# A change to a kernel

A Trainium2 kernel in Tile. Each change is traced through the code before it is run; then its result is given, and at the end why.

## The inputs

From the reference program:

~~~python
kernel_name = 'mk_seq_preln_d1_jaxref_r4_e22d92'
~~~

The reference program's inputs, by name, type and shape:

~~~text
L0_attn_x: float32 [4, 2048, 256]
L0_attn_mask: int32 [4, 512]
L0_attn_Wq: float32 [256, 256]
L0_attn_bq: float32 [256]
L0_attn_Wk: float32 [256, 256]
L0_attn_bk: float32 [256]
L0_attn_Wv: float32 [256, 256]
L0_attn_bv: float32 [256]
L0_attn_Wo: float32 [256, 256]
L0_attn_bo: float32 [256]
L0_ffn_router_w: float32 [8, 256]
L0_ffn_w1: float32 [8, 512, 256]
L0_ffn_b1: float32 [8, 512]
L0_ffn_w2: float32 [8, 256, 512]
L0_ffn_b2: float32 [8, 256]
~~~

## The kernel

This version passes the check below. Parts that the changes do not touch are left out, as marked.

~~~python
from contextlib import ExitStack
import concourse.bass as bass
import concourse.tile as tile
from concourse import mybir
from concourse.bass import ds, ts
from concourse.masks import make_identity, make_upper_triangular
from concourse._compat import with_exitstack
F32 = mybir.dt.float32
I32 = mybir.dt.int32
U32 = mybir.dt.uint32
AF = mybir.ActivationFunctionType
ALU = mybir.AluOpType
AX = mybir.AxisListType
P = 128
HEADS = 16
HD = 16
# ... lines 17 to 19 left out
def kernel_body(
    ctx: ExitStack,
    tc: tile.TileContext,
    x: bass.AP,
    wq: bass.AP,
    wk: bass.AP,
    wv: bass.AP,
    wo: bass.AP,
    bq: bass.AP,
    bk: bass.AP,
    bv: bass.AP,
    bo: bass.AP,
    rw: bass.AP,
    w1: bass.AP,
    b1: bass.AP,
    w2: bass.AP,
    b2: bass.AP,
    out: bass.AP,
):
    nc = tc.nc
    B, S, D = x.shape
    E, _, F = w1.shape
    TB = 512
    NT = TB // P
    NCC = D // P
    NFC = F // P
    NB = S // TB
    NG = 4
    HH = HEADS // 2
# ... lines 49 to 71 stand in the diff
    grp = ctx.enter_context(tc.tile_pool(name="grp", bufs=2))
    moe = ctx.enter_context(tc.tile_pool(name="moe", bufs=2))
    small = ctx.enter_context(tc.tile_pool(name="small", bufs=2))
    dram = ctx.enter_context(tc.tile_pool(name="dram", bufs=1, space=bass.MemoryType.DRAM))
    psum = ctx.enter_context(tc.tile_pool(name="psum", bufs=7, space=bass.MemoryType.PSUM))
    ps_s = ctx.enter_context(tc.tile_pool(name="ps_s", bufs=1, space=bass.MemoryType.PSUM))
    ctx.enter_context(
        tc.manual_schedule(engines={mybir.EngineType.SP})
    )
    def bank(shape, name):
        return psum.tile(shape, F32, tag="ps", name=name)
    blocks = [(b, i * TB) for b in range(B) for i in range(NB)]
    def load_x(n: int):
        b, s0 = blocks[n]
        xt = att.tile([P, NT, D], F32, tag="x", bufs=4, name=f"x_{n}")
        nc.scalar.dma_start(xt, x[b, s0 : s0 + TB, :].rearrange("(t p) d -> p t d", p=P))
        return xt
    xs = {0: load_x(0)}
    def load_square(w, name):
        t = wpool.tile([P, NCC, D], F32, tag=name, name=name)
# ... lines 92 to 97 left out
    bq_sb = const.tile([P, NCC], F32, tag="bq", name="bq_sb")
    nc.scalar.dma_start(bq_sb, bq)
    bk_sb = const.tile([P, NCC], F32, tag="bk", name="bk_sb")
    nc.scalar.dma_start(bk_sb, bk)
    bv_bc = const.tile([P, D], F32, tag="bv", name="bv_bc")
    nc.scalar.dma_start(bv_bc, bv.partition_broadcast(P))
    bo_bc = const.tile([P, D], F32, tag="bo", name="bo_bc")
    nc.scalar.dma_start(bo_bc, bo.partition_broadcast(P))
    rw_sb = const.tile([P, NCC, W], F32, tag="rw", name="rw_sb")
    nc.vector.memset(rw_sb, 0.0)
    nc.scalar.dma_start(rw_sb[:, :, 0:E], rw.rearrange("(cc p) e -> p cc e", p=P))
    b1_sb = const.tile([P, E * NFC], F32, tag="b1", name="b1_sb")
    nc.scalar.dma_start(b1_sb, b1)
    ident = const.tile([P, P], F32, tag="ident", name="ident")
    make_identity(nc, ident)
    causal = const.tile([P, P], F32, tag="causal", name="causal")
    make_upper_triangular(nc, causal)
    ones = const.tile([P, P], F32, tag="ones", name="ones")
    nc.vector.memset(ones, 1.0)
    before = const.tile([P, P], F32, tag="before", name="before")
    nc.vector.tensor_tensor(before, causal, ident, ALU.subtract)
    own = const.tile([P, HH, HD], F32, tag="own", name="own")
    nc.gpsimd.memset(own, 1.0)
    nc.gpsimd.affine_select(
        out=own, in_=own, compare_op=ALU.is_ge, fill=0.0, base=0,
        pattern=[[-HD, HH], [0, HD]], channel_multiplier=1,
    )
    nc.gpsimd.affine_select(
        out=own, in_=own, compare_op=ALU.is_ge, fill=0.0, base=HD - 1,
        pattern=[[HD, HH], [0, HD]], channel_multiplier=-1,
    )
    heads = const.tile([P, NCC, W], F32, tag="heads", name="heads")
    nc.vector.memset(heads, 0.0)
    for m in range(NCC):
        nc.vector.tensor_copy(heads[:, m, m * HH : (m + 1) * HH], own[:, :, 0])
    spread = const.tile([P, NCC, HH, HD], F32, tag="spread", name="spread")
    nc.gpsimd.memset(spread, 0.0)
    for t in range(NT):
        nc.gpsimd.affine_select(
            out=spread, in_=spread, compare_op=ALU.not_equal, fill=1.0, base=-W * t,
            pattern=[[-HH, NCC], [-1, HH], [0, HD]], channel_multiplier=1,
        )
    parity = const.tile([P, 2], F32, tag="parity", name="parity")
    for par in range(2):
        nc.vector.tensor_reduce(parity[:, par : par + 1], own[:, par::2, 0], AX.X, ALU.add)
# ... lines 143 to 149 stand in the diff
        allow_small_or_imprecise_dtypes=True,
    )
    vpads = []
    for i in range(2):
        vp = const.tile([P, NT, HH, 2 * W], F32, tag=f"vpad{i}", name=f"vpad_{i}")
        nc.gpsimd.memset(vp, 0.0)
        vpads.append(vp)
    neghalf = const.tile([P, NT], F32, tag="neghalf", name="neghalf")
    nc.vector.memset(neghalf, -0.5)
# ... lines 159 to 190 stand in the diff
    def apart(inst, key):
        tc.declare_no_dep(inst, group=key, reason="disjoint rows")
        tc.add_to_no_dep_group(key, inst)
# ... lines 194 to 205 stand in the diff
            for t in range(NT):
                nc.tensor.transpose(pt[:, t, :], src[:, t, ts(cc, P)], ident)
            nc.scalar.copy(dst[:, cc, :], pt.rearrange("p t i -> p (t i)"))
    def layernorm(src, dst):
        st = small.tile([P, NT, 6], F32, tag="st", name="st")
        mv = small.tile([P, NT, 2], F32, tag="mv", name="mv")
        for t in range(NT):
            nc.vector.bn_stats(st[:, t, :], src[:, t, :])
            nc.vector.bn_aggr(mv[:, t, :], st[:, t, :])
        rstd = small.tile([P, NT], F32, tag="rstd", name="rstd")
        nc.vector.tensor_scalar_add(rstd, mv[:, :, 1], LN_EPS)
        nc.gpsimd.tensor_tensor(rstd, rstd, neghalf, ALU.pow)
        shift = small.tile([P, NT], F32, tag="shift", name="shift")
        nc.vector.scalar_tensor_tensor(
            shift, mv[:, :, 0], -1.0, rstd, ALU.mult, ALU.mult
        )
        for t in range(NT):
            if t % 2:
                nc.scalar.activation(
                    dst[:, t, :], src[:, t, :], AF.Identity,
                    bias=shift[:, t : t + 1], scale=rstd[:, t : t + 1],
                )
                continue
            nc.vector.tensor_scalar(
                dst[:, t, :], src[:, t, :], mv[:, t, 0:1], rstd[:, t : t + 1],
                ALU.subtract, ALU.mult,
            )
    def elu1(ps, bias, dst):
        ex = att.tile([P, TB], F32, tag="ex", bufs=2, name="ex")
        nc.scalar.activation(ex, ps, AF.Exp, bias=bias)
        nc.scalar.activation(dst, ps, AF.Relu, bias=bias)
        nc.vector.scalar_tensor_tensor(dst, ex, 1.0, dst, ALU.min, ALU.add)
    made = {}
    zlast = [None]
    def stage_a(n: int):
        b, s0 = blocks[n]
        xt = xs.pop(n)
        if n + 1 < len(blocks):
            xs[n + 1] = load_x(n + 1)
        xn = att.tile([P, NT, D], F32, tag="xn", name=f"xn_{n}")
        layernorm(xt, xn)
        nc.gpsimd.tensor_tensor(
            xt, xt, bo_bc.unsqueeze(1).to_broadcast([P, NT, D]), ALU.add
        )
        yield
        xnT = att.tile([P, NCC, TB], F32, tag="xnT", name=f"xnT_{n}")
        transposed(xn, xnT, "xn")
        yield
        qT = att.tile([P, NCC, TB], F32, tag="qT", name=f"qT_{n}")
        kT = att.tile([P, NCC, TB], F32, tag="kT", bufs=2, name=f"kT_{n}")
        for w, bias, dst in ((wk_sb, bk_sb, kT), (wq_sb, bq_sb, qT)):
            for m in range(NCC):
                pp = bank([P, TB], "pp")
                for cc in range(NCC):
                    nc.tensor.matmul(
                        pp, w[:, cc, ts(m, P)], xnT[:, cc, :],
                        start=(cc == 0), stop=(cc == NCC - 1),
                    )
                elu1(pp, bias[:, m : m + 1], dst[:, m, :])
            yield
        z = att.tile([P, NCC, TB], F32, tag="z", name=f"z_{n}")
        carry = small.tile([P, NCC], F32, tag="carry", name=f"carry_{n}")
        for m in range(NCC):
            nc.vector.tensor_tensor_scan(
                z[:, m, :], kT[:, m, :], kT[:, m, :],
                0.0 if s0 == 0 else zlast[0][:, m : m + 1], ALU.add, ALU.bypass,
# ... lines 272 to 278 stand in the diff
            pv = bank([P, 2, D], "pv")
            for j in range(2):
                for cc in range(NCC):
                    nc.tensor.matmul(
                        pv[:, j, :], xnT[:, cc, ts(2 * t2 + j, P)], wv_sb[:, cc, :],
                        start=(cc == 0), stop=(cc == NCC - 1),
                    )
            for j in range(2):
                nc.vector.tensor_tensor(
                    vp_v[:, 2 * t2 + j],
                    pv[:, j, :].rearrange("p (q s d) -> p q s d", s=2, d=HD),
                    bv_bc.rearrange("p (q s d) -> p q s d", s=2, d=HD),
                    ALU.add,
                )
        yield
        k_tok = att.tile([P, NT, D], F32, tag="k_tok", bufs=2, name=f"k_tok_{n}")
        for t2 in range(NT // 2):
            pk = bank([P, 2, D], "pk")
            for j in range(2):
                for m in range(NCC):
                    nc.tensor.transpose(
                        pk[:, j, ts(m, P)], kT[:, m, ts(2 * t2 + j, P)], ident
                    )
            nc.scalar.copy(k_tok[:, 2 * t2 : 2 * t2 + 2, :], pk)
        yield
        pd = bank([P, P], "pd")
        for m in range(NCC):
            for t in range(NT):
                nc.tensor.matmul(
                    pd[W * t : W * t + W, :], heads[:, m, :], z[:, m, ts(t, P)],
# ... lines 309 to 311 left out
        rden = small.tile([P, P], F32, tag="rden", name="rden")
        nc.vector.tensor_scalar_add(rden, pd, DEN_EPS)
        nc.vector.reciprocal(rden, rden)
        yield
        qs = att.tile([P, NCC, TB], F32, tag="qs", bufs=2, name=f"qs_{n}")
        prs = [bank([P, NCC, P], f"pr_{t}") for t in range(NT)]
        for m in range(NCC):
            for t in range(NT):
                part = slice(W * t, W * t + W)
                nc.tensor.matmul(
                    prs[t][:, m, :], spread[part, m], rden[part, :], start=True, stop=True,
                    tile_position=(W * t, 0),
                )
        for t in range(NT):
            nc.vector.tensor_tensor(
                qs[:, :, ts(t, P)], qT[:, :, ts(t, P)], prs[t], ALU.mult
            )
        made[n] = (xt, kT, qs, k_tok, vp, vp_v)
        yield
    summed = {}
    sstate = [None]
    def stage_b(n: int):
        b, s0 = blocks[n]
        xt, kT, qs, k_tok, vp, vp_v = made.pop(n)
        vT = att.tile([P, NCC, TB], F32, tag="vT", bufs=2, name=f"vT_{n}")
        if s0 == 0:
            st = small.tile([P, NCC, 2, HD], F32, tag="S", bufs=2, name=f"S_{n}")
            nc.vector.memset(st, 0.0)
# ... lines 340 to 351 stand in the diff
                for g in range(NG):
                    part = slice(W * g, W * g + W)
                    nc.tensor.matmul(
                        sc[g][:, m, :, :], kT[part, m, ts(c, P)], qM[part, m, :, :],
                        start=True, stop=True,
                    )
            for g in range(NG):
                nc.vector.tensor_tensor(
                    at[:, g].rearrange("p m r i -> p (m r) i"),
                    sc[g].rearrange("p m r i -> p (m r) i"),
                    causal.unsqueeze(1).to_broadcast([P, NCC * 2, P]),
                    ALU.mult,
                )
            return at
        at = scores(0)
        yield
        for c in range(NT):
            nxt = scores(c + 1) if c + 1 < NT else None
            yield
            st = sstate[0]
            pn = bank([P, NCC, P], "pn")
            for m in range(NCC):
                for g in range(NG):
                    part = slice(W * g, W * g + W)
                    nc.tensor.matmul(
                        pn[part, m, :], st[part, m], qs[part, m, ts(c, P)],
# ... lines 378 to 380 left out
            for m in range(NCC):
                for par in range(2):
                    for g in range(NG):
                        nc.tensor.matmul(
                            pn[W * g : W * g + W, m, :],
                            vp[:, c, NG * m + g, W * par : W * par + W],
                            at[:, g, m, par, :],
                            start=False, stop=(par == 1), skip_group_check=True,
                            tile_position=(0, W * g),
                        )
            nc.scalar.copy(vT[:, :, ts(c, P)], pn)
            if s0 + (c + 1) * P < S:
                for m in range(NCC):
                    for g in range(NG):
                        nc.tensor.matmul(
                            state_ps[W * g : W * g + W, m],
                            k_tok[:, c, P * m + W * g : P * m + W * g + W],
                            vp_v[:, c, NG * m + g],
                            start=(s0 == 0 and c == 0 and m == 0), stop=True,
                            skip_group_check=True, tile_position=(0, W * g),
                        )
                st = small.tile([P, NCC, 2, HD], F32, tag="S", bufs=2, name=f"S_{n}_{c}")
                nc.vector.tensor_tensor(
                    st, state_ps, own2.unsqueeze(1).to_broadcast([P, NCC, 2, HD]), ALU.mult
                )
                sstate[0] = st
# ... lines 407 to 419 stand in the diff
            px = bank([P, 2, D], "px")
            for j in range(2):
                for cc in range(NCC):
                    nc.tensor.matmul(
                        px[:, j, :], vT[:, cc, ts(2 * t2 + j, P)], wo_sb[:, cc, :],
                        start=(cc == 0), stop=(cc == NCC - 1),
                    )
            pair = slice(2 * t2, 2 * t2 + 2)
            nc.vector.tensor_tensor(x1[:, pair, :], px, xt[:, pair, :], ALU.add)
        xn2 = att.tile([P, NT, R], F32, tag="xn2", bufs=2, name=f"xn2_{n}")
        layernorm(x1, xn2[:, :, 0:D])
        yield
        xn2T = att.tile([P, NCC, TB], F32, tag="xn2T", name=f"xn2T_{n}")
        transposed(xn2, xn2T, "xn2")
        yield
        pl = bank([P, P], "pl")
        for cc in range(NCC):
            for t in range(NT):
                nc.tensor.matmul(
                    pl[W * t : W * t + W, :], rw_sb[:, cc, :], xn2T[:, cc, ts(t, P)],
                    start=(cc == 0), stop=(cc == NCC - 1), skip_group_check=True,
                    tile_position=(0, W * t),
                )
        lT = small.tile([P, P], F32, tag="lT", name="lT")
        nc.scalar.copy(lT, pl)
        plt = bank([P, NT, W], "plt")
# ... lines 446 to 462 stand in the diff
        prio_b = prio.unsqueeze(1).to_broadcast([P, NT, E])
        tops = []
        for r in range(2):
            top = small.tile([P, NT], F32, tag=f"top{r}", name="top")
            nc.vector.tensor_reduce(top, lg, AX.X, ALU.max)
            eq = small.tile([P, NT, E], F32, tag=f"eq{r}", name="eq")
            nc.vector.tensor_tensor(eq, lg, wide(top), ALU.is_equal)
            nc.vector.tensor_tensor(eq, eq, prio_b, ALU.mult)
            first = small.tile([P, NT], F32, tag=f"first{r}", name="first")
            nc.vector.tensor_reduce(first, eq, AX.X, ALU.max)
            nc.vector.tensor_tensor(sel[:, :, r, :], eq, wide(first), ALU.is_equal)
            if r == 0:
                nc.vector.scalar_tensor_tensor(
# ... lines 476 to 481 stand in the diff
        nc.tensor.matmul(
            pc[:, 0].rearrange("p m e -> p (m e)"), before, sel_f, start=True, stop=True
        )
        nc.tensor.matmul(
# ... lines 486 to 502 stand in the diff
        slot_f = small.tile([P, M], F32, tag="slot_f", name="slot_f")
# ... lines 504 to 539 stand in the diff
        )
        more = small.tile([P, E, J], F32, tag="more", bufs=1, name="more")
        nc.vector.tensor_tensor(
            more, num.unsqueeze(2).to_broadcast([P, E, J]),
            steps.unsqueeze(1).to_broadcast([P, E, J]), ALU.is_gt,
# ... lines 545 to 551 stand in the diff
        nc.vector.tensor_tensor(take, have, cum, ALU.subtract)
        nc.vector.tensor_scalar(take, take, float(N), 0.0, ALU.add, ALU.max)
        nc.vector.tensor_tensor(take, take, have, ALU.min)
# ... lines 555 to 570 stand in the diff
            hot, te.unsqueeze(2).to_broadcast([P, N, E]),
            count[:, 0:E].unsqueeze(1).to_broadcast([P, N, E]), ALU.is_equal,
        )
        prod = small.tile([P, N, E], F32, tag="prod", bufs=1, name="prod")
        nc.vector.tensor_tensor(
            prod, hot, row0.unsqueeze(1).to_broadcast([P, N, E]), ALU.mult
        )
# ... lines 578 to 629 stand in the diff
                w1t, w1[ds(state[j]["e"], 1), :, :].rearrange("o (cc p) f -> p (o cc) f", p=P)
            )
            state[j]["w1"] = w1t
        def fetch_out(j):
            e = state[j]["e"]
            w2t = moe.tile([P, NFC, D], F32, tag="w2", bufs=3, name=f"w2_{j}")
            nc.sync.dma_start(
                w2t, w2[ds(e, 1), :, :].rearrange("o (fc p) d -> p (o fc) d", p=P)
            )
            b2t = moe.tile([P, D], F32, tag="b2", bufs=3, name=f"b2_{j}")
            nc.sync.dma_start(b2t, b2[ds(e, 1), :].to_broadcast([P, D]))
            state[j]["w2"], state[j]["b2"] = w2t, b2t
        def turned(j):
# ... lines 643 to 656 stand in the diff
                    nc.tensor.transpose(pt[:, cc, a, :], xs_t[:, a, ts(cc, P)], ident)
            nc.vector.tensor_copy(
                xT.rearrange("p c s -> p (c s)"), pt.rearrange("p c a s -> p (c a s)")
            )
            state[j]["xs"] = xT
        def hidden(j):
            xT, w1t, bias = (state[j][key] for key in ("xs", "w1", "bias"))
            hT = moe.tile([P, NFC, ST], F32, tag="hT", name="hT")
            for f2 in range(NFC // 2):
                ph = bank([P, 2, ST], "ph")
                for i in range(2):
                    f = 2 * f2 + i
                    for cc in range(NCC):
                        nc.tensor.matmul(
                            ph[:, i, :], w1t[:, cc, ts(f, P)], xT[:, cc, :],
                            start=(cc == 0), stop=(cc == NCC - 1),
                        )
                for i in range(2):
                    f = 2 * f2 + i
                    nc.scalar.activation(
                        hT[:, f, :], ph[:, i, :], AF.Gelu, bias=bias[:, f : f + 1]
# ... lines 678 to 686 stand in the diff
                    nc.tensor.matmul(
# ... lines 688 to 706 stand in the diff
        for j in range(LEAD):
            fetch_rows(j)
            if j < LEAD - 1:
                fetch_in(j)
# ... lines 711 to 717 stand in the diff
            if j + 1 < J:
                turned(j + 1)
            if j + LEAD < J:
                fetch_rows(j + LEAD)
            if j + LEAD - 1 < J:
# ... lines 723 to 786 stand in the diff
            self.todo = todo
            self.it = slot_tiles(todo)
            self.steps = 0
        def step(self, n=1):
            for _ in range(n):
                if next(self.it, "end") == "end":
# ... lines 793 to 808 stand in the diff
            gens.append(stage_a(s))
        if 0 <= s - 1 < NBLK:
            gens.append(stage_b(s - 1))
        if s - 2 >= 0:
            gens.append(stage_c(s - 2))
        limit = 2 * (open_tiles - 3)
        left = max(0, limit - work.steps)
        upto = min([n + 2 for n in begins if n + 2 >= s])
        if s == NBLK + 1:
            left = max(0, left - 2 * HOLD)
        share = -(-left // (upto - s + 1))
        ran = 0
        order = 20
        i = 0
        while gens:
            for it in list(gens):
                if next(it, "end") == "end":
                    gens.remove(it)
                i += 1
                while ran < share and ran * order < i * share:
                    work.step()
                    ran += 1
        while ran < share:
# ... lines 832 to 851 stand in the diff
    import numpy as _np
    import concourse.bacc as _bacc
    import concourse.tile as _tile
    from concourse import mybir as _mybir
    from concourse.bass_utils import run_bass_kernel_spmd as _run
    g = {k: _np.asarray(v) for k, v in inputs.items()}
    host = {
        'x': g['L0_attn_x'],
        'wq': g['L0_attn_Wq'],
        'wk': g['L0_attn_Wk'],
        'wv': g['L0_attn_Wv'],
        'wo': g['L0_attn_Wo'],
        'bq': g['L0_attn_bq'].reshape(-1, 128).T,
        'bk': g['L0_attn_bk'].reshape(-1, 128).T,
        'bv': g['L0_attn_bv'],
        'bo': g['L0_attn_bo'],
        'rw': g['L0_ffn_router_w'].T,
        'w1': g['L0_ffn_w1'].transpose(0, 2, 1),
        'b1': g['L0_ffn_b1'].reshape(-1, 128).T,
        'w2': g['L0_ffn_w2'].transpose(0, 2, 1),
        'b2': g['L0_ffn_b2'],
# ... lines 873 to 875 left out
    for name, a in host.items():
        a = _np.ascontiguousarray(a)
        arrays[f"in_{name}_dram"] = a
        args.append(nc.dram_tensor(f"in_{name}_dram", a.shape, _mybir.dt.from_np(a.dtype), kind="ExternalInput").ap())
    for i, (shape, dtype) in enumerate(_OUTS):
        dt = _mybir.dt.from_np(_np.dtype(dtype))
        args.append(nc.dram_tensor(f"out_{i}_dram", shape, dt, kind="ExternalOutput").ap())
# ... lines 883 to 885 left out
    got = tuple(r.results[0][f"out_{i}_dram"] for i in range(len(_OUTS)))
    return got[0]
~~~

## The check

Each version is built for the chip and then run in the instruction-level simulator with its race detector on. The run must end, and the outputs must be finite and agree with the reference within bounds. A version can fail by a data race, a semaphore race, a deadlock, NaN or inf, wrong values, a read of memory that it has not written, or a refusal by the build. The simulator fills memory that was never written with NaN and refuses most reads of bytes that still belong to an earlier tile. Tile gives a tile its slot at its first write; tiles of one tag take their slots in the order in which the code first writes them, while other ready work may be reordered; a deadlock over slots is found when the kernel is built.

## Change 1, to the kernel above

~~~diff
--- before.py
+++ after.py
@@ -49,23 +49,17 @@
     W = 32
     ST = 256
     NS = ST // P
-    GROUPS = ((0, 12), (12, 16))
-    ROUND_ENDS = ((3, 4, 6, 8, 10, 12), (16,))
-    group_of = {n: g for g, (lo, hi) in enumerate(GROUPS) for n in range(lo, hi)}
+    ROUND_ENDS = (3, 4, 6, 8, 10, 12, 14, NB * B)
     ROUNDS = []
-    for (lo, hi), ends in zip(GROUPS, ROUND_ENDS):
-        taken, counts = 0, []
-        for n in ends:
-            rows_in = 2 * (n - lo) * TB
-            upto = max(0, -(-(rows_in - E * (ST - 1)) // ST))
-            if n == hi:
-                upto = (rows_in + E * (ST - 1)) // ST
-            counts.append(upto - taken)
-            taken = upto
-        ROUNDS.append(counts)
-    CAP = [(hi - lo) * TB for lo, hi in GROUPS]
-    CAP = [c + ST for c in CAP]
-    SPARE = [E * c for c in CAP]
+    for n in ROUND_ENDS:
+        upto = max(0, -(-(2 * n * TB - E * (ST - 1)) // ST))
+        if n == NB * B:
+            upto = (2 * n * TB + E * (ST - 1)) // ST
+        ROUNDS.append(upto - sum(ROUNDS))
+    CAP = NB * B * TB + ST
+    SPARE = E * CAP
+    NOWHERE = SPARE + ST
+    R = D + 4
     const = ctx.enter_context(tc.tile_pool(name="const", bufs=1))
     wpool = ctx.enter_context(tc.tile_pool(name="weights", bufs=1))
     att = ctx.enter_context(tc.tile_pool(name="att", bufs=1))
@@ -143,7 +137,7 @@
     prio = const.tile([P, E], F32, tag="prio", name="prio")
     for e in range(E):
         nc.vector.memset(prio[:, e : e + 1], float(E - e))
-    NK = max(max(max(r) for r in ROUNDS), max(CAP) // ST + 1) + 1
+    NK = max(max(ROUNDS), CAP // ST + 1) + 1
     count = const.tile([P, NK], F32, tag="count", name="count")
     nc.gpsimd.iota(
         count, pattern=[[1, NK]], base=0, channel_multiplier=0,
@@ -159,32 +153,32 @@
     own2 = const.tile([P, 2, HD], F32, tag="own2", name="own2")
     nc.vector.tensor_copy(own2, parity.unsqueeze(2).to_broadcast([P, 2, HD]))
     state_ps = ps_s.tile([P, NCC, 2, HD], F32, tag="state", name="state_ps")
-    R = D + 4
-    rows = [
-        dram.tile([SPARE[g] + ST, R], F32, tag=f"rows{g}", name=f"rows_{g}")
-        for g in range(len(GROUPS))
-    ]
-    NOWHERE = 2 * TB * max(hi - lo for lo, hi in GROUPS)
-    ys = [
-        dram.tile([NOWHERE + sum(ROUNDS[g]) * ST, D], F32, tag=f"ys{g}", name=f"ys_{g}")
-        for g in range(len(GROUPS))
-    ]
-    x1s = [
-        dram.tile([P, NT, D], F32, tag=f"x1d{n}", name=f"x1d_{n}") for n in range(len(blocks))
-    ]
-    zero = const.tile([P, NS, R], F32, tag="zero", name="zero")
-    nc.gpsimd.memset(zero, 0.0)
+    rows = dram.tile([NOWHERE + E * ST, R], F32, tag="rows", name="rows")
+    out_rows = out.rearrange("b s d -> (b s) d")
+    none = const.tile([P, NS, R], F32, tag="none", name="none")
+    nc.gpsimd.memset(none, 0.0)
     nc.gpsimd.iota(
-        zero[:, :, D:], pattern=[[P, NS], [0, R - D]], base=NOWHERE, channel_multiplier=1,
+        none[:, :, D], pattern=[[P, NS]], base=0, channel_multiplier=1,
         allow_small_or_imprecise_dtypes=True,
     )
-    token = const.tile([P, NT, R - D], F32, tag="token", name="token")
+    token = const.tile([P, NT], F32, tag="token", name="token")
     nc.gpsimd.iota(
-        token, pattern=[[2 * P, NT], [0, R - D]], base=0, channel_multiplier=2,
+        token, pattern=[[P, NT]], base=0, channel_multiplier=1,
         allow_small_or_imprecise_dtypes=True,
     )
-    writes = {g: [] for g in range(len(GROUPS))}
-    results = {g: [] for g in range(len(GROUPS))}
+    down = const.tile([P, NS], F32, tag="down", name="down")
+    nc.gpsimd.iota(
+        down, pattern=[[-P, NS]], base=ST - 1, channel_multiplier=-1,
+        allow_small_or_imprecise_dtypes=True,
+    )
+    nowhere = const.tile([P, NS, E], F32, tag="nowhere", name="nowhere")
+    nc.gpsimd.iota(
+        nowhere, pattern=[[P, NS], [ST, E]], base=NOWHERE, channel_multiplier=1,
+        allow_small_or_imprecise_dtypes=True,
+    )
+    writes = []
+    stored = []
+    added = [[]]
     AFTER = mybir.DependencyInfo(mybir.DependencyClass.Sync, mybir.DependencyReason.DATA)
     def ins_of(i):
         return getattr(i, "ins", i)
@@ -194,12 +188,12 @@
     def after(inst, others):
         for o in others:
             tc.add_manual_dep(inst, o.name, AFTER, reason="rows written before")
-    def zeros(dst):
-        return nc.sync.dma_start(dst.rearrange("(a p) d -> p a d", p=P), zero)
-    def clear_spare(g: int):
-        i = ins_of(zeros(rows[g][SPARE[g] : SPARE[g] + ST, :]))
-        apart(i, f"rows{g}")
-        writes[g].append(i)
+    def clear_spare():
+        i = ins_of(nc.sync.dma_start(
+            rows[SPARE : SPARE + ST, :].rearrange("(a p) d -> p a d", p=P), none
+        ))
+        apart(i, "rows")
+        writes.append(i)
     def transposed(src, dst, name):
         for cc in range(NCC):
             pt = bank([P, NT, P], f"pt_{name}")
@@ -272,7 +266,7 @@
             )
         nc.vector.tensor_copy(carry, z[:, :, TB - 1])
         zlast[0] = carry
-        nc.gpsimd.tensor_tensor(z, z, qT, ALU.mult)
+        nc.vector.tensor_tensor(z, z, qT, ALU.mult)
         vp = vpads[n % 2]
         vp_v = vp.rearrange("p t q (s d) -> p t q s d", s=4)[:, :, :, 0::3, :]
         for t2 in range(NT // 2):
@@ -340,12 +334,11 @@
             sstate[0] = st
         def scores(c):
             qM = att.tile([P, NCC, 2, P], F32, tag="qM", bufs=2, name="qM")
-            nc.gpsimd.tensor_tensor(
-                qM,
-                qs[:, :, ts(c, P)].unsqueeze(2).to_broadcast([P, NCC, 2, P]),
-                parity.unsqueeze(1).unsqueeze(3).to_broadcast([P, NCC, 2, P]),
-                ALU.mult,
-            )
+            for par in range(2):
+                nc.scalar.activation(
+                    qM[:, :, par, :], qs[:, :, ts(c, P)], AF.Copy,
+                    scale=parity[:, par : par + 1],
+                )
             at = att.tile([P, NG, NCC, 2, P], F32, tag="at", bufs=2, name="at")
             sc = [bank([P, NCC, 2, P], f"sc_{g}") for g in range(NG)]
             for m in range(NCC):
@@ -407,13 +400,45 @@
             at = nxt
             yield
         summed[n] = (xt, vT)
-    ends, wts, taken, bases = {}, {}, {}, {}
+    bases = const.tile([P, E], F32, tag="base", name="bases")
+    nc.vector.tensor_scalar_mul(bases, count[:, 0:E], float(CAP))
+    ends = const.tile([P, E, 2 * NT + 1], F32, tag="ends", name="ends")
+    nc.vector.tensor_copy(ends[:, :, 0], bases)
+    taken = const.tile([P, E], F32, tag="taken", name="taken")
+    nc.vector.memset(taken, 0.0)
     keepone = const.tile([P, E, 2 * NT + 1], F32, tag="keepone", name="keepone")
     nc.vector.memset(keepone, 1.0)
     nc.vector.memset(keepone[:, :, 0:1], 0.0)
+    padded = []
+    def no_choice(sel, at_slot, upto):
+        both = small.tile([P, NS, E], F32, tag="both", bufs=1, name="both")
+        nc.vector.tensor_tensor(both, sel[:, 0:NS, 0, :], sel[:, 0:NS, 1, :], ALU.add)
+        row = small.tile([P, NS, E], F32, tag="row", bufs=1, name="row")
+        by = at_slot.rearrange("p (t k) e -> p t k e", k=2)
+        nc.vector.tensor_tensor(row, by[:, 0:NS, 0, :], by[:, 0:NS, 1, :], ALU.add)
+        nc.vector.tensor_tensor(
+            row, row, upto[:, :, 1 : 2 * NS : 2].rearrange("p e t -> p t e"), ALU.subtract
+        )
+        nc.vector.tensor_tensor(
+            row, row, down.unsqueeze(2).to_broadcast([P, NS, E]), ALU.add
+        )
+        away = small.tile([P, NS, E], F32, tag="away", bufs=1, name="away")
+        nc.vector.tensor_tensor(away, nowhere, row, ALU.subtract)
+        nc.vector.tensor_tensor(away, away, both, ALU.mult)
+        to = small.tile([P, NS, E], U32, tag="pad_to", bufs=1, name="pad_to")
+        nc.vector.tensor_tensor(to, row, away, ALU.add)
+        for a in range(NS):
+            for e in range(E):
+                i = ins_of(nc.gpsimd.indirect_dma_start(
+                    out=rows[:, :],
+                    out_offset=bass.IndirectOffsetOnAxis(ap=to[:, a, e : e + 1], axis=0),
+                    in_=none[:, a, :], in_offset=None,
+                ))
+                apart(i, "rows")
+                padded.append(i)
+                writes.append(i)
     def stage_c(n: int):
-        g = group_of[n]
-        lo, hi = GROUPS[g]
+        b, s0 = blocks[n]
         xt, vT = summed.pop(n)
         x1 = xt
         for t2 in range(NT // 2):
@@ -446,17 +471,12 @@
         nc.tensor.transpose(plt.rearrange("p t w -> p (t w)"), lT, ident)
         lg = small.tile([P, NT, E], F32, tag="lg", name="lg")
         nc.vector.tensor_copy(lg, plt[:, :, 0:E])
-        nc.sync.dma_start(x1s[n], x1)
-        yield
-        if n == lo:
-            wts[g] = grp.tile([P, (hi - lo) * NT, 2], F32, tag="wt", name=f"wt_{g}")
-            ends[g] = grp.tile([P, E, 2 * NT + 1], F32, tag="ends", name=f"ends_{g}")
-            taken[g] = grp.tile([P, E], F32, tag="taken", name=f"taken_{g}")
-            bases[g] = grp.tile([P, E], F32, tag="base", name=f"base_{g}")
-            nc.vector.tensor_scalar_mul(bases[g], count[:, 0:E], float(CAP[g]))
-            nc.vector.tensor_copy(ends[g][:, :, 0], bases[g])
-            nc.vector.memset(taken[g], 0.0)
-        tiles = slice((n - lo) * NT, (n - lo + 1) * NT)
+        i = ins_of(nc.scalar.dma_start(
+            out[b, s0 : s0 + TB, :].rearrange("(t p) d -> p t d", p=P), x1
+        ))
+        apart(i, "out")
+        stored.append(i)
+        yield
         sel = small.tile([P, NT, 2, E], F32, tag="sel", name="sel")
         def wide(v):
             return v.unsqueeze(2).to_broadcast([P, NT, E])
@@ -476,6 +496,19 @@
                     lg, sel[:, :, 0, :], -3.0e38, lg, ALU.mult, ALU.add
                 )
             tops.append(top)
+        ed = small.tile([P, NT], F32, tag="ed", name="ed")
+        nc.vector.tensor_tensor(ed, tops[0], tops[1], ALU.subtract)
+        nc.scalar.activation(xn2[:, :, D + 2], ed, AF.Tanh, scale=0.5)
+        nc.vector.tensor_scalar(
+            xn2[:, :, D + 1], xn2[:, :, D + 2], -0.5, 0.5, ALU.mult, ALU.add
+        )
+        nc.vector.tensor_scalar_add(xn2[:, :, D], token, float(n * TB))
+        chosen = small.tile([P, NT, E], F32, tag="chosen", name="chosen")
+        nc.vector.tensor_tensor(
+            chosen, sel[:, :, 0, :],
+            count[:, 0:E].unsqueeze(1).to_broadcast([P, NT, E]), ALU.mult,
+        )
+        nc.vector.tensor_reduce(xn2[:, :, D + 3], chosen, AX.X, ALU.add)
         sel_f = sel.rearrange("p t k e -> p (t k e)")
         M = 2 * NT
         pc = bank([P, 2, M, E], "pc")
@@ -486,17 +519,19 @@
             pc[:, 1].rearrange("p m e -> p (m e)"), ones, sel_f, start=True, stop=True
         )
         nc.vector.tensor_copy(
-            ends[g][:, :, 1 : M + 1].rearrange("p e m -> p m e"), pc[:, 1]
+            ends[:, :, 1 : M + 1].rearrange("p e m -> p m e"), pc[:, 1]
         )
         upto = small.tile([P, E, M + 1], F32, tag="upto", name="upto")
         nc.vector.tensor_tensor_scan(
             upto.rearrange("p e m -> p (e m)"), keepone.rearrange("p e m -> p (e m)"),
-            ends[g].rearrange("p e m -> p (e m)"), 0.0, ALU.mult, ALU.add,
+            ends.rearrange("p e m -> p (e m)"), 0.0, ALU.mult, ALU.add,
         )
         at_slot = small.tile([P, M, E], F32, tag="at_slot", name="at_slot")
         nc.vector.tensor_tensor(
             at_slot, pc[:, 0], upto[:, :, 0:M].rearrange("p e m -> p m e"), ALU.add
         )
+        if n == 0:
+            no_choice(sel, at_slot, upto)
         nc.vector.tensor_tensor(
             at_slot, at_slot, sel.rearrange("p t k e -> p (t k) e"), ALU.mult
         )
@@ -504,36 +539,26 @@
         nc.vector.tensor_reduce(slot_f, at_slot, AX.X, ALU.add)
         slots = small.tile([P, M], U32, tag="slots", name="slots")
         nc.vector.tensor_copy(slots, slot_f)
-        nc.vector.tensor_copy(ends[g][:, :, 0], upto[:, :, M])
+        nc.vector.tensor_copy(ends[:, :, 0], upto[:, :, M])
         for k in range(2):
-            nc.gpsimd.tensor_scalar_add(
-                xn2[:, :, D:], token, float(2 * TB * (n - lo) + k)
-            )
             for t in range(NT):
                 s = ins_of(nc.gpsimd.indirect_dma_start(
-                    out=rows[g][:, :],
+                    out=rows[:, :],
                     out_offset=bass.IndirectOffsetOnAxis(
                         ap=slots[:, 2 * t + k : 2 * t + k + 1], axis=0
                     ),
                     in_=xn2[:, t, :], in_offset=None,
                 ))
-                apart(s, f"rows{g}")
-                writes[g].append(s)
-            yield
-        ed = small.tile([P, NT], F32, tag="ed", name="ed")
-        nc.vector.tensor_tensor(ed, tops[0], tops[1], ALU.subtract)
-        nc.scalar.activation(ed, ed, AF.Tanh, scale=0.5)
-        for k in range(2):
-            nc.vector.tensor_scalar(
-                wts[g][:, tiles, k], ed, 0.5 - k, 0.5, ALU.mult, ALU.add
-            )
-        yield
-    def plan(g: int, r: int):
-        N = ROUNDS[g][r]
-        last = r == len(ROUNDS[g]) - 1
+                apart(s, "rows")
+                after(s, padded)
+                writes.append(s)
+        yield
+    def plan(r: int):
+        N = ROUNDS[r]
+        last = r == len(ROUNDS) - 1
         num = small.tile([P, E], F32, tag="num", name="num")
-        nc.vector.tensor_tensor(num, ends[g][:, :, 0], bases[g], ALU.subtract)
-        J = CAP[g] // ST
+        nc.vector.tensor_tensor(num, ends[:, :, 0], bases, ALU.subtract)
+        J = CAP // ST
         steps = small.tile([P, J], F32, tag="steps", name="steps")
         nc.vector.tensor_scalar(
             steps, count[:, 0:J], float(ST), 0.0 if last else float(ST - 1), ALU.mult, ALU.add
@@ -545,7 +570,7 @@
         )
         have = small.tile([P, E], F32, tag="have", name="have")
         nc.vector.tensor_reduce(have, more, AX.X, ALU.add)
-        nc.vector.tensor_tensor(have, have, taken[g], ALU.subtract)
+        nc.vector.tensor_tensor(have, have, taken, ALU.subtract)
         cum = small.tile([P, E], F32, tag="cum", name="cum")
         nc.vector.tensor_tensor_scan(cum, have, have, 0.0, ALU.add, ALU.bypass)
         take = small.tile([P, E], F32, tag="take", name="take")
@@ -555,16 +580,16 @@
         nc.vector.tensor_tensor_scan(cum, take, take, 0.0, ALU.add, ALU.bypass)
         row0 = small.tile([P, E], F32, tag="row0", name="row0")
         nc.vector.tensor_tensor(row0, take, cum, ALU.subtract)
-        nc.vector.tensor_tensor(row0, row0, taken[g], ALU.add)
-        nc.vector.scalar_tensor_tensor(row0, row0, float(ST), bases[g], ALU.mult, ALU.add)
-        nc.vector.tensor_tensor(taken[g], taken[g], take, ALU.add)
+        nc.vector.tensor_tensor(row0, row0, taken, ALU.add)
+        nc.vector.scalar_tensor_tensor(row0, row0, float(ST), bases, ALU.mult, ALU.add)
+        nc.vector.tensor_tensor(taken, taken, take, ALU.add)
         cnt = count[:, 0:N]
         hot = small.tile([P, N, E], F32, tag="hot", bufs=1, name="hot")
         nc.vector.tensor_tensor(
             hot, cum.unsqueeze(1).to_broadcast([P, N, E]),
             cnt.unsqueeze(2).to_broadcast([P, N, E]), ALU.is_le,
         )
-        te = small.tile([P, N], F32, tag="te", name="te")
+        te = grp.tile([P, N], F32, tag="te", name=f"te_{r}")
         nc.vector.tensor_reduce(te, hot, AX.X, ALU.add)
         nc.vector.tensor_scalar_min(te, te, float(E - 1))
         nc.vector.tensor_tensor(
@@ -578,52 +603,58 @@
         off = small.tile([P, N], F32, tag="off", name="off")
         nc.vector.tensor_reduce(off, prod, AX.X, ALU.add)
         nc.vector.scalar_tensor_tensor(off, cnt, float(ST), off, ALU.mult, ALU.add)
+        behind = None
         if last:
+            nc.vector.tensor_scalar(num, num, -float(ST), 0.0, ALU.add, ALU.max)
+            nc.vector.tensor_tensor(num, num, bases, ALU.add)
+            nc.vector.tensor_tensor(
+                prod, hot, num.unsqueeze(1).to_broadcast([P, N, E]), ALU.mult
+            )
+            final = small.tile([P, N], F32, tag="final", bufs=1, name="final")
+            nc.vector.tensor_reduce(final, prod, AX.X, ALU.add)
+            nc.vector.tensor_tensor(final, off, final, ALU.min)
+            behind = grp.tile([P, N], F32, tag="behind", bufs=1, name="behind")
+            nc.vector.tensor_tensor(behind, off, final, ALU.subtract)
+            off = final
             full = small.tile([P, N], F32, tag="full", name="full")
             nc.vector.tensor_tensor(
                 full, cum[:, E - 1 : E].to_broadcast([P, N]), cnt, ALU.is_gt
             )
-            nc.vector.scalar_tensor_tensor(off, off, -float(SPARE[g]), full, ALU.add, ALU.mult)
-            nc.vector.tensor_scalar_add(off, off, float(SPARE[g]))
-        where = grp.tile([P, 2, N], I32, tag="where", name=f"where_{g}_{r}")
+            nc.vector.scalar_tensor_tensor(off, off, -float(SPARE), full, ALU.add, ALU.mult)
+            nc.vector.tensor_scalar_add(off, off, float(SPARE))
+        where = grp.tile([P, 2, N], I32, tag="where", name=f"where_{r}")
         nc.vector.tensor_copy(where[:, 0, :], te)
         nc.vector.tensor_copy(where[:, 1, :], off)
-        b1t = grp.tile([P, N, NFC], F32, tag="b1t", name=f"b1t_{g}_{r}")
+        b1t = grp.tile([P, N, NFC], F32, tag="b1t", name=f"b1t_{r}")
         b1_v = b1_sb.rearrange("p (e f) -> p f e", f=NFC)
         for f in range(NFC):
             nc.vector.tensor_tensor(
                 prod, hot, b1_v[:, f, :].unsqueeze(1).to_broadcast([P, N, E]), ALU.mult
             )
             nc.vector.tensor_reduce(b1t[:, :, f], prod, AX.X, ALU.add)
-        if last:
-            tail = grp.tile([P, E], I32, tag="tail", name=f"tail_{g}")
-            nc.vector.tensor_copy(tail, ends[g][:, :, 0])
-            for e in range(E):
-                at_row = nc.sync.value_load(
-                    tail[0:1, e : e + 1], min_val=0, max_val=SPARE[g] - ST
-                )
-                i = ins_of(zeros(rows[g][ds(at_row, ST), :]))
-                apart(i, f"rows{g}")
-                writes[g].append(i)
-        return where, b1t
+        return where, te, b1t, behind
     def slot_tiles(todo):
         plans, state = {}, {}
         def fetch_rows(j):
-            g, r, k = todo[j]
-            if (g, r) not in plans:
-                plans[g, r] = plan(g, r)
-            where, b1t = plans[g, r]
+            r, k = todo[j]
+            if r not in plans:
+                plans[r] = plan(r)
+            where, te, b1t, behind = plans[r]
             e = nc.sync.value_load(where[0:1, 0, k : k + 1], min_val=0, max_val=E - 1)
             row = nc.sync.value_load(
-                where[0:1, 1, k : k + 1], min_val=0, max_val=rows[g].shape[0] - ST
-            )
-            xs_t = moe.tile([P, NS, R], F32, tag="xs", bufs=3, name=f"xs_{g}_{r}_{k}")
+                where[0:1, 1, k : k + 1], min_val=0, max_val=SPARE
+            )
+            xs_t = moe.tile([P, NS, R], F32, tag="xs", bufs=3, name=f"xs_{r}_{k}")
             i = ins_of(nc.sync.dma_start(
-                xs_t, rows[g][ds(row, ST), :].rearrange("(a p) d -> p a d", p=P)
+                xs_t, rows[ds(row, ST), :].rearrange("(a p) d -> p a d", p=P)
             ))
-            tc.add_to_no_dep_group(f"rows{g}", i)
-            after(i, writes[g])
-            state[j] = {"e": e, "xs": xs_t, "bias": b1t[:, k, :]}
+            tc.add_to_no_dep_group("rows", i)
+            after(i, writes)
+            state[j] = {
+                "e": e, "xs": xs_t, "bias": b1t[:, k, :], "te": te[:, k : k + 1],
+                "behind": None if behind is None else behind[:, k : k + 1],
+                "stored": list(stored),
+            }
         def fetch_in(j):
             w1t = moe.tile([P, NCC, F], F32, tag="w1", bufs=3, name=f"w1_{j}")
             nc.sync.dma_start(
@@ -643,14 +674,18 @@
             xs_t = state[j]["xs"]
             xT = moe.tile([P, NCC, ST], F32, tag="xT", name="xT")
             to = moe.tile([P, NS], U32, tag="to", bufs=4, name=f"to_{j}")
-            g, r, k = todo[j]
-            past = moe.tile([P, NS], F32, tag="past", name="past")
-            nc.vector.tensor_scalar(
-                past, xs_t[:, :, D], float(NOWHERE), float((sum(ROUNDS[g][:r]) + k) * ST),
-                ALU.is_ge, ALU.mult,
-            )
-            nc.vector.tensor_tensor(to, xs_t[:, :, D], past, ALU.add)
-            state[j]["to"] = to
+            nc.vector.tensor_copy(to, xs_t[:, :, D])
+            wt = moe.tile([P, NS], F32, tag="wt", bufs=3, name=f"wt_{j}")
+            nc.vector.scalar_tensor_tensor(
+                wt, xs_t[:, :, D + 3], state[j]["te"], xs_t[:, :, D + 2],
+                ALU.is_equal, ALU.mult,
+            )
+            nc.vector.tensor_tensor(wt, wt, xs_t[:, :, D + 1], ALU.add)
+            if state[j]["behind"] is not None:
+                nc.vector.scalar_tensor_tensor(
+                    wt, token[:, 0:NS], state[j]["behind"], wt, ALU.is_ge, ALU.mult
+                )
+            state[j]["to"], state[j]["wt"] = to, wt
             pt = bank([P, NCC, NS, P], "pt_xs")
             for cc in range(NCC):
                 for a in range(NS):
@@ -678,9 +713,13 @@
                     )
             state[j]["hT"] = hT
         def output(j):
-            g, r, k = todo[j]
             mine = state.pop(j)
-            w2t, b2t, hT, to = (mine[key] for key in ("w2", "b2", "hT", "to"))
+            w2t, b2t, hT, to, wt = (mine[key] for key in ("w2", "b2", "hT", "to", "wt"))
+            bias = moe.tile([P, NS, D], F32, tag="wb2", name="wb2")
+            for a in range(NS):
+                nc.scalar.activation(
+                    bias[:, a, :], b2t, AF.Copy, scale=wt[:, a : a + 1]
+                )
             py = bank([P, NS, D], "py")
             for a in range(NS):
                 for f in range(NFC):
@@ -688,19 +727,23 @@
                         py[:, a, :], hT[:, f, ts(a, P)], w2t[:, f, :],
                         start=(f == 0), stop=(f == NFC - 1),
                     )
-            yt = moe.tile([P, NS, D], F32, tag="y", name=f"y_{g}_{r}_{k}")
-            nc.vector.tensor_tensor(
-                yt, py, b2t.unsqueeze(1).to_broadcast([P, NS, D]), ALU.add
-            )
+            yt = moe.tile([P, NS, D], F32, tag="y", bufs=3, name=f"y_{j}")
+            for a in range(NS):
+                nc.vector.scalar_tensor_tensor(
+                    yt[:, a, :], py[:, a, :], wt[:, a : a + 1], bias[:, a, :],
+                    ALU.mult, ALU.add,
+                )
             def store():
+                mark = []
                 for a in range(NS):
                     i = ins_of(nc.gpsimd.indirect_dma_start(
-                        out=ys[g][:, :],
+                        out=out_rows, in_=yt[:, a, :], in_offset=None, compute_op=ALU.add,
                         out_offset=bass.IndirectOffsetOnAxis(ap=to[:, a : a + 1], axis=0),
-                        in_=yt[:, a, :], in_offset=None,
                     ))
-                    apart(i, f"ys{g}")
-                    results[g].append(i)
+                    apart(i, "out")
+                    after(i, added[-1] + mine["stored"])
+                    mark.append(i)
+                added.append(mark)
             return store
         J = len(todo)
         LEAD = 3
@@ -711,7 +754,7 @@
         fetch_out(0)
         yield
         turned(0)
-        store = None
+        wait = []
         for j in range(J + 1):
             if j < J:
                 hidden(j)
@@ -723,64 +766,15 @@
                 fetch_in(j + LEAD - 1)
             if j < J:
                 yield
-            if store is not None:
-                store()
-                store = None
             if j > 0:
-                store = output(j - 1)
-                if todo[j - 1][0] != todo[min(j, J - 1)][0] or j == J:
-                    store()
-                    store = None
+                wait.append(output(j - 1))
+            while len(wait) > (j < J):
+                wait.pop(0)()
             if j + 1 < J:
                 fetch_out(j + 1)
             if j < J:
                 yield
-    def combine(g: int):
-        lo, hi = GROUPS[g]
-        def begin(n):
-            x1 = att.tile([P, NT, D], F32, tag="x", bufs=4, name=f"x1l_{n}")
-            nc.sync.dma_start(x1, x1s[n])
-            got = att.tile([P, NT, 2, D], F32, tag="at", bufs=2, name=f"got_{n}")
-            first = 2 * TB * (n - lo)
-            i = ins_of(nc.sync.dma_start(
-                got,
-                ys[g][first : first + 2 * TB, :].rearrange("(t p k) d -> p t k d", p=P, k=2),
-            ))
-            tc.add_to_no_dep_group(f"ys{g}", i)
-            after(i, results[g])
-            return x1, got
-        def end(n, x1, got):
-            b, s0 = blocks[n]
-            for t in range(NT):
-                for k in range(2):
-                    nc.vector.scalar_tensor_tensor(
-                        x1[:, t, :], got[:, t, k, :],
-                        wts[g][:, (n - lo) * NT + t, k : k + 1], x1[:, t, :],
-                        ALU.mult, ALU.add,
-                    )
-            return lambda: nc.sync.dma_start(
-                out[b, s0 : s0 + TB, :].rearrange("(t p) d -> p t d", p=P), x1
-            )
-        got = begin(lo)
-        store = None
-        for n in range(lo, hi):
-            nxt = begin(n + 1) if n + 1 < hi else None
-            if store is not None:
-                store()
-            yield
-            store = end(n, *got)
-            got = nxt
-            yield
-        store()
-    tiles_of = {
-        (g, r): [(g, r, k) for k in range(c)]
-        for g, counts in enumerate(ROUNDS)
-        for r, c in enumerate(counts)
-    }
-    begins = {}
-    for g, hs in enumerate(ROUND_ENDS):
-        for r, n in enumerate(hs):
-            begins[n - 1] = (g, r)
+    begins = {n - 1: r for r, n in enumerate(ROUND_ENDS)}
     HOLD = 5
     class Work:
         def __init__(self, todo):
@@ -793,16 +787,10 @@
                     return False
                 self.steps += 1
             return True
-    todo0 = [t for r in range(len(ROUNDS[0])) for t in tiles_of[0, r]]
-    todo1 = [t for r in range(len(ROUNDS[1])) for t in tiles_of[1, r]]
-    todo = todo0 + todo1
-    work = Work(todo)
+    work = Work([(r, k) for r, c in enumerate(ROUNDS) for k in range(c)])
     open_tiles = 0
     NBLK = len(blocks)
-    done0 = None
-    clear_spare(0)
-    clear_spare(1)
-    per_slot = [0] * (NBLK + 2)
+    clear_spare()
     for s in range(NBLK + 2):
         gens = []
         if s < NBLK:
@@ -832,20 +820,8 @@
             work.step()
             ran += 1
         if s - 2 in begins:
-            g, r = begins[s - 2]
-            open_tiles += ROUNDS[g][r]
-    n0 = 2 * len(todo0) + 3
-    while work.steps < n0:
-        work.step()
-    done0 = combine(0)
-    i = 0
+            open_tiles += ROUNDS[begins[s - 2]]
     while work.step():
-        i += 1
-        if i % 8 != 7:
-            next(done0, None)
-    for _ in done0:
-        pass
-    for _ in combine(1):
         pass
 _OUTS = [((4, 2048, 256), 'float32')]
 def kernel(**inputs):
~~~

### Trace

1. The hunks in order.
 - Constants: two groups become one; `ROUNDS` becomes a flat list, `CAP` and `SPARE` become scalars.
 - `rows` becomes one DRAM tile; `ys` and `x1s` go; `zero` becomes `none`; `down` and `nowhere` are new; `token` shrinks.
 - `z*qT` moves to Vector, `qM` to ScalarE.
 - `bases`, `ends`, `taken` become const; `no_choice` is new.
 - `stage_c` stores x1 into `out` and packs id, weights and expert into columns D..D+3 of `xn2`.
 - `plan` gains `te` and `behind`; `turned` forms `wt`; `output` scales, then accumulates into `out` by indirect DMA.
 - `combine` goes; the driver is simpler.

2. Round arithmetic, with S=2048, TB=512, B=4: 16 blocks. Taking E=8, n=3 gives ceil((3072-2040)/256)=5, then 4, 8, 8, 8, 8, 8, and the last (16384+2040)//256=71 minus 49 = 22. Non-last rounds can always be filled: of 2nTB rows at most E*255 lie outside full tiles. CAP=8448, J=33, NK=35, so `count[:, 0:J]` and `count[:, 0:N]` fit. SPARE=67584, exact in fp32.

3. Are padding rows written before a short expert's tile is read? `row` = at_slot[k=0]+at_slot[k=1]-upto[2t+1] = base + (chosen before this token). Adding `down` = 255-(128t+p) gives base+255-(not chosen before). Non-choosers therefore fill base+255 downwards to base+c, each once, with c the choosers among tokens 0..255. Choosers have `both`=1 and go to `nowhere` = NOWHERE+128a+p+256e, unique and below NOWHERE+E*ST. Slice `1 : 2*NS : 2` gives indices 1 and 3, two entries. The call stands before `at_slot` is masked in place. Every row base..base+255 thus has data.

4. Can a pad overwrite a real row? Tokens 0..255 land below base+c; later tokens may land on pads, and each real scatter has `after(s, padded)`. `padded` holds all 16 DMAs before the first real scatter. The Trainium skill (DMA) says the same queue does not order a DMA after an earlier one's writes and the completion semaphore does; the Sync dependency supplies it.

5. Duplicate destinations in one accumulate? The DMA rules say duplicates within one accumulating DMA lose additions. A pad carries the id 128a+p of a token that did not choose e, so it differs from every real row of e. A full or shifted tile covers contiguous rows of one expert, each token once. The spare tile has ids 0..255. The two DMAs of a tile (a=0,1) are unordered with each other but name disjoint rows throughout.

6. Are accumulates of different tiles ordered? A token occurs in two experts, and a shifted tile repeats earlier tokens. `after(i, added[-1] + mine["stored"])` waits for both DMAs of the previous tile, and `added.append(mark)` follows the loop, so the chain is complete. The first tile sees `[[]]`.

7. Is x1 in `out` before accumulation? `stored` is appended before the first yield of the routing part, and the snapshot is taken in `fetch_rows(j)`, at or after `plan(r)`. Any token in `ends` at plan time has its block's store in the list. Pads and spare name block 0, stored before the first round opens. Later blocks' stores touch other bytes.

8. Could `plan` see a half-updated `ends`? From the matmuls through the copy into `ends[:, :, 0]` to the scatters there is no yield, so `ends` and `writes` advance together. `limit = 2*(open_tiles-3)`: `fetch_rows(j+3)` runs in step 2j+2, so its index is at most open_tiles-1. All reads of closed rounds are real rows.

9. Last round. `num` becomes base+max(num-256,0), chosen by `hot`; `final`=min(off, that); `behind`=off-final. Example num=300: tiles at 0 and 256; the second moves to 44 with behind=212, and positions 0..211 get weight 0 by `is_ge`. Rows 256..299 sit at 212..255 and count once. For num=100: final=base, behind=0, pads have weight 0. An unused tile goes to SPARE, within `max_val=SPARE` and SPARE+256 rows; its weights are zero.

10. Weights: D+2=tanh(ed/2), D+1=0.5-0.5tanh. First choice, where D+3 equals `te`: 0.5+0.5tanh; second: 0.5-0.5tanh. A pad's D+3=0 equals te for expert 0, but D+2=0. All four columns are written before the scatter. The id n*512+128t+p matches `(b s)` and the `(t p)` layout of the x1 store. The result wt*(y)+wt*b2 is correct.

11. Slots. `wt` bufs=3: turned(j+1) takes the slot of j-2, whose output was emitted in iteration j-1. `to` bufs=4: it takes that of j-3; store(j-2) runs in iteration j and store(j-3) in j-1, so it is free. `y` bufs=3: y_{j-1} takes the slot of y_{j-4}, long stored. `te` and `where` bufs=2: at the first fetch of round r+2, turned(j+1) is past, and rounds of at least 4 tiles put all of round r behind j. `x` bufs=4: x_{s+1} takes the slot of x_{s-3}, whose store was emitted in slot s-1. At j=J `while len(wait) > (j < J)` drains both. No slot cycle appears.

12. Operands. `AF.Copy` with `scale=parity[:, par:par+1]` is a [128,1] pointer scale, which ACTIVATE takes; output and input are both [P,2,128]. Accumulate is issued from GpSimd, the required queue. `z*qT` on Vector reads SBUF at partition 0 twice. GpSimd touches no PSUM in the new code.

13. Space. Additions are `wb2` 4096 B, one more `y` 2048 B, `more` up 256 B and small tiles; the `wt`, `ends` and other grp copies go. With F=512 the visible tiles sum to roughly 204,000 B against about 208 KiB, more than 5 KiB clear. PSUM stays at 7+1 banks.

14. Waits gone with `combine`: reads of `ys` and the final stores. Nothing else reads those buffers, and no SP instruction waits on a later one: `fetch_rows` waits on `writes`, all emitted earlier.

15. Weighing: no fault was found. The riskiest new access is the accumulate into `out`, closed by `after(i, added[-1] + mine["stored"])` and by the distinct pad ids. Remaining doubt lies in whether the builder or detector treats the whole-`out` scatter by real addresses. The forecast is that the version passes.

Verdict before the run: it passes the check (chance of passing: 77 in 100).

### Result

The version failed with a data race.

~~~text
RaceCondition: Single-core race (core 0)
WRITE(rows_165) without proper synchronization with prior op WRITE(rows_165) that updates DMASW0_49 to 48, but this WRITE only waited on DMASW0_49 >= 32. Both are SDMA packets (numbered per (queue, engine) ring, over the whole run, in the order their producers registered them): prior is packet #16 on SWDGE queue 0 (qPoolDynamic) engine 15; current is packet #18 on SWDGE queue 0 (qPoolDynamic) engine 0: different SDMA engines of one queue, and nothing but a waited semaphore orders packets across engines. Remedy: wait the earlier DMA's semaphore before issuing the later one, or keep every packet [cut]
Prior Instruction I-984 :  PL DMACopy wait:S[DMASW0_49]>=32 out=[dt.float32@rows_165_set:[[260, 69888], [1, 260]]] in=[dt.float32@none_166_set+260:[[520, 128], [1, 260]], dt.uint32@pad_to_935_set+15:[[16, 128], [1, 1]], R[Pool_last_index_982]] queue=qPoolDynamic mode=Copy oob_is_err=True cce_op=AluOpType.bypass single_packet=False ant_dge_precooked=False  update:S[DMASW0_49]+=16
Current Instruction I-999 :  PL DMACopy wait:S[DMASW2_49]>=32 out=[dt.float32@rows_165_set:[[260, 69888], [1, 260]]] in=[dt.float32@xn2_0_724_set+520:[[1040, 128], [1, 260]], dt.uint32@slots_988_set+4:[[8, 128], [1, 1]], R[Pool_last_index_997]] queue=qPoolDynamic mode=Copy oob_is_err=True cce_op=AluOpType.bypass single_packet=False ant_dge_precooked=False  update:S[DMASW2_49]+=16
~~~

## Trying a fix

The prior write, I-984, reads `pad_to` at 15: the pad of a=1, e=7. It raises DMASW0_49 to 48. The current write, I-999, reads `slots` at 4 and `xn2` at 520: k=0, t=2. Only DMASW0_49 >= 32 is covered for it; its printed wait is DMASW2_49 >= 32. Tokens from 256 on may land on pads, so step 4's edge was needed but produced no wait. Each scatter first calls `apart(s, "rows")`, while every pad is in that same group; likely this declaration removes the edges of `after(s, padded)` too. Reads of `rows` only join the group and never declare. The repair must leave pad-to-scatter edges outside the declaration: a group of their own does so and keeps other scatters free. Accumulates have the same slip: they declare against "out", where `stored` and `added` stand. They should join without declaring. The message's remedy is cut.

~~~diff
--- before.py
+++ after.py
@@ -435,5 +435,5 @@
                     in_=none[:, a, :], in_offset=None,
                 ))
-                apart(i, "rows")
+                apart(i, "pads")
                 padded.append(i)
                 writes.append(i)
@@ -741,5 +741,5 @@
                         out_offset=bass.IndirectOffsetOnAxis(ap=to[:, a : a + 1], axis=0),
                     ))
-                    apart(i, "out")
+                    tc.add_to_no_dep_group("out", i)
                     after(i, added[-1] + mine["stored"])
                     mark.append(i)
~~~

Scatters no longer declare themselves independent of the pads, so their edges should become waits for all 16 pads. Accumulates keep edges to the x1 stores and to earlier accumulates, while an x1 store still ignores accumulates on other blocks' rows. No tile or byte is added. New edges run back in program order, so a cycle is unlikely. The risk is that the group was not what removed the edge, or that another fault was hidden. A pass is more likely than not. Chance of passing: 66 in 100.

The patched version passed the check.

The run confirms that the two moved declarations suffice for the check; it was not run on a chip. It does not tell whether the manual edge or the tracked dependency now supplies the wait. The "pads" line is a cure: pads share real rows. The accumulate hunk was tested only together with it, so its race is not proven. It gives up some overlap: the disjoint accumulates of one tile, a=0 and a=1, are no longer exempt from each other, and an accumulate is now tracked against every earlier x1 store, not only those in `mine["stored"]`. The try says that the message's remedy is cut; only its second half is, and the first, to wait for the earlier DMA's semaphore before issuing the later one, is printed.

## Why change 1 failed

The deciding rule is on the Trainium skill's DMA page: nothing orders DMAs across engines except a completion semaphore that is waited for.

The pads and the real scatters all declared themselves independent in the group "rows", although they share rows, and the scatter of t=2 was issued without a wait that covers the last pad. With the pads outside that group the race is gone.

Before the change no declaration covered overlapping writes. Scatters of `rows` went to distinct slots, `clear_spare` and the zeros at `tail` wrote other rows, and the reads, which do overlap the writes, never declared themselves independent.

A chip would be harmed. Pads of expert e fill base+c to base+255, and its tokens from t=2 on start at base+c. A late pad can replace a real row and give wrong values.

The trace in hindsight. Step 4 went wrong: "the completion semaphore does; the Sync dependency supplies it". That `add_manual_dep` yields a completion wait between two DMAs declared independent of each other was assumed. The printed code gave a warning: in the kernel before the change, `after(i, writes[g])` and `after(i, results[g])` stand only on reads that call `tc.add_to_no_dep_group` without `declare_no_dep`. The change was the first to put `after` on DMAs that also declare themselves.

Steps 6 and 7 rest on the same assumption for `apart(i, "out")` with `after(i, added[-1] + mine["stored"])`, and step 15 named this access as closed. Those accumulates may have raced too, but the failing run stopped earlier and shows nothing of them. In the patched version they join "out" without declaring, so they stay tracked against earlier accumulates and x1 stores; a later x1 store is exempt from them and touches other rows.

The pad geometry in step 3 and, with E=8, the round counts in step 2 recount correctly.

To carry over. When a change declares overlapping accesses, at least one of them a write, independent in one no-dependency group and relies on a manual edge to order them, treat the pair as unordered unless a completion wait is shown. Keep only truly disjoint writes exempt from each other, and check which pairs were declared independent before.
